# Layer 0 schedule: order of units within a batch, order of GpSimd's expert-matrix work, and the last normalisation of a batch carried into the next

A Trainium2 kernel in raw Bass, reviewed for correctness before it was run.

## The reference

~~~python
import numpy as np
import jax
import jax.numpy as jnp
def _softmax(x, axis=-1):
    return jax.nn.softmax(x, axis=axis)
def _gelu(x):
    return jax.nn.gelu(x, approximate=True)
def _silu(x):
    return jax.nn.silu(x)
def _sigmoid(x):
    return jax.nn.sigmoid(x)
def _layernorm(x, axis=-1, eps=1e-05):
    m = jnp.mean(x, axis=axis, keepdims=True)
    v = jnp.var(x, axis=axis, keepdims=True)
    return (x - m) / jnp.sqrt(v + eps)
def _scatter_add(tgt, idx, src, axis=0):
    return tgt.at[idx].add(src)
def _segment_sum(src, seg, n):
    return jax.ops.segment_sum(src, seg, n)
kernel_name = 'mk_prb_d2_jaxref_r4_11d51d'
def setup_inputs(seed: int=0):
    np.random.seed(seed)
    _w = jnp.asarray
    def _L0_attn_setup():
        import jax, jax.numpy as jnp
        import numpy as np
        DIM_Q = 256
        DIM_K = 256
        DIM_V = 256
        OUT_DIM = 256
        B, N = (4, 512)
        def _layer_norm(h, gamma, beta, eps=1e-05):
            mu = jnp.mean(h, axis=-1, keepdims=True)
            var = jnp.mean(jnp.square(h - mu), axis=-1, keepdims=True)
            return (h - mu) * jax.lax.rsqrt(var + eps) * gamma + beta
        key = jax.random.key(seed)
        ks = jax.random.split(key, 8)
        s_in = 1.0 / np.sqrt(DIM_Q)
        s_v = 1.0 / np.sqrt(DIM_V)
        return {'x': jax.random.normal(ks[0], (B, N, DIM_Q), dtype=jnp.float32), 'Wq': jax.random.normal(ks[1], (DIM_Q, DIM_K), dtype=jnp.float32) * s_in, 'Wk': jax.random.normal(ks[2], (DIM_Q, DIM_K), dtype=jnp.float32) * s_in, 'Wv': jax.random.normal(ks[3], (DIM_Q, DIM_V), dtype=jnp.float32) * s_in, 'Wfc': jax.random.normal(ks[4], (DIM_V, OUT_DIM), dtype=jnp.float32) * s_v, 'bfc': jax.random.normal(ks[5], (OUT_DIM,), dtype=jnp.float32) * 0.02, 'gamma': jnp.ones((DIM_V,), dtype=jnp.float32), 'beta': jnp.zeros((DIM_V,), dtype=jnp.float32)}
    _L0_attn_in = _L0_attn_setup()
    def _L0_ffn_setup():
        import jax, jax.numpy as jnp
        import numpy as np
        HIDDEN = 256
        INTER = 1024
        key = jax.random.key(seed)
        k1, k2, k3, k4, k5 = jax.random.split(key, 5)
        hidden_states = jax.random.normal(k1, (4, 512, HIDDEN), dtype=jnp.float32)
        W1 = jax.random.normal(k2, (HIDDEN, INTER), dtype=jnp.float32) * (1.0 / np.sqrt(HIDDEN))
        b1 = jax.random.normal(k3, (INTER,), dtype=jnp.float32) * 0.02
        W2 = jax.random.normal(k4, (INTER, HIDDEN), dtype=jnp.float32) * (1.0 / np.sqrt(INTER))
        b2 = jax.random.normal(k5, (HIDDEN,), dtype=jnp.float32) * 0.02
        return {'hidden_states': hidden_states, 'W1': W1, 'b1': b1, 'W2': W2, 'b2': b2}
    _L0_ffn_in = _L0_ffn_setup()
    def _L1_attn_setup():
        import jax, jax.numpy as jnp
        import numpy as np
        GROUP = 64
        MAX_REL = 32
        def _silu(x):
            return x * jax.nn.sigmoid(x)
        def _ln(x, w, b, eps=1e-05):
            m = x.mean(-1, keepdims=True)
            v = ((x - m) ** 2).mean(-1, keepdims=True)
            return (x - m) / jnp.sqrt(v + eps) * w + b
        def _rope(x):
            n, d = (x.shape[-2], x.shape[-1])
            half = d // 2
            pos = jnp.arange(n, dtype=x.dtype)
            inv_freq = 10000.0 ** (-jnp.arange(half, dtype=x.dtype) / half)
            sinusoid = pos[:, None] * inv_freq[None, :]
            sin, cos = (jnp.sin(sinusoid), jnp.cos(sinusoid))
            x1, x2 = (x[..., :half], x[..., half:])
            return jnp.concatenate([x1 * cos - x2 * sin, x2 * cos + x1 * sin], axis=-1)
        key = jax.random.key(seed)
        ks = jax.random.split(key, 8)
        B, N, D, QK, H = (4, 1024, 256, 64, 512)
        s = 0.02
        return {'x': jax.random.normal(ks[0], (B, N, D), dtype=jnp.float32), 'ln1_w': jnp.ones((D,), jnp.float32), 'ln1_b': jnp.zeros((D,), jnp.float32), 'Wqk': jax.random.normal(ks[1], (QK, D), jnp.float32) * s, 'bqk': jnp.zeros((QK,), jnp.float32), 'Wv': jax.random.normal(ks[2], (H, D), jnp.float32) * s, 'bv': jnp.zeros((H,), jnp.float32), 'Wg': jax.random.normal(ks[3], (H, D), jnp.float32) * s, 'bg': jnp.zeros((H,), jnp.float32), 'Wo': jax.random.normal(ks[4], (D, H), jnp.float32) * s, 'bo': jnp.zeros((D,), jnp.float32), 'ln2_w': jnp.ones((D,), jnp.float32), 'ln2_b': jnp.zeros((D,), jnp.float32), 'gamma': jax.random.normal(ks[5], (4, QK), jnp.float32) * 0.02, 'beta': jnp.zeros((4, QK), jnp.float32), 'pos_emb': jax.random.normal(ks[6], (2 * MAX_REL + 1,), jnp.float32)}
    _L1_attn_in = _L1_attn_setup()
    def _L1_ffn_setup():
        import jax, jax.numpy as jnp
        import numpy as np
        DIM = 256
        HID = 512
        E = 8
        K = 2
        R = 16
        B_, S_ = (2, 256)
        def _lora_in(xf, W, b, A, B):
            base = jnp.einsum('td,ehd->teh', xf, W)
            low = jnp.einsum('ter,ehr->teh', jnp.einsum('td,erd->ter', xf, A), B)
            return base + low + b
        def _lora_out(g, W, b, A, B):
            base = jnp.einsum('teh,edh->ted', g, W)
            low = jnp.einsum('ter,edr->ted', jnp.einsum('teh,erh->ter', g, A), B)
            return base + low + b
        key = jax.random.key(seed)
        ks = jax.random.split(key, 14)
        n = lambda k, shape, scale: jax.random.normal(k, shape, jnp.float32) * scale
        inp = {'x': jax.random.normal(ks[0], (B_, S_, DIM), jnp.float32), 'Wg': n(ks[1], (E, DIM), DIM ** (-0.5)), 'W1': n(ks[2], (E, HID, DIM), DIM ** (-0.5)), 'b1': jnp.zeros((E, HID), jnp.float32), 'A1': n(ks[3], (E, R, DIM), DIM ** (-0.5)), 'B1': n(ks[4], (E, HID, R), 0.01), 'W2': n(ks[5], (E, DIM, HID), HID ** (-0.5)), 'b2': jnp.zeros((E, DIM), jnp.float32), 'A2': n(ks[6], (E, R, HID), HID ** (-0.5)), 'B2': n(ks[7], (E, DIM, R), 0.01), 'W3': n(ks[8], (E, HID, DIM), DIM ** (-0.5)), 'b3': jnp.zeros((E, HID), jnp.float32), 'A3': n(ks[9], (E, R, DIM), DIM ** (-0.5)), 'B3': n(ks[10], (E, HID, R), 0.01)}
        return inp
    _L1_ffn_in = _L1_ffn_setup()
    _d = {'L0_attn_x': _L0_attn_in['x'], 'L0_attn_Wq': _L0_attn_in['Wq'], 'L0_attn_Wk': _L0_attn_in['Wk'], 'L0_attn_Wv': _L0_attn_in['Wv'], 'L0_attn_Wfc': _L0_attn_in['Wfc'], 'L0_attn_bfc': _L0_attn_in['bfc'], 'L0_attn_gamma': _L0_attn_in['gamma'], 'L0_attn_beta': _L0_attn_in['beta'], 'L0_ffn_W1': _L0_ffn_in['W1'], 'L0_ffn_b1': _L0_ffn_in['b1'], 'L0_ffn_W2': _L0_ffn_in['W2'], 'L0_ffn_b2': _L0_ffn_in['b2'], 'L1_attn_ln1_w': _L1_attn_in['ln1_w'], 'L1_attn_ln1_b': _L1_attn_in['ln1_b'], 'L1_attn_Wqk': _L1_attn_in['Wqk'], 'L1_attn_bqk': _L1_attn_in['bqk'], 'L1_attn_Wv': _L1_attn_in['Wv'], 'L1_attn_bv': _L1_attn_in['bv'], 'L1_attn_Wg': _L1_attn_in['Wg'], 'L1_attn_bg': _L1_attn_in['bg'], 'L1_attn_Wo': _L1_attn_in['Wo'], 'L1_attn_bo': _L1_attn_in['bo'], 'L1_attn_ln2_w': _L1_attn_in['ln2_w'], 'L1_attn_ln2_b': _L1_attn_in['ln2_b'], 'L1_attn_gamma': _L1_attn_in['gamma'], 'L1_attn_beta': _L1_attn_in['beta'], 'L1_attn_pos_emb': _L1_attn_in['pos_emb'], 'L1_ffn_Wg': _L1_ffn_in['Wg'], 'L1_ffn_W1': _L1_ffn_in['W1'], 'L1_ffn_b1': _L1_ffn_in['b1'], 'L1_ffn_A1': _L1_ffn_in['A1'], 'L1_ffn_B1': _L1_ffn_in['B1'], 'L1_ffn_W2': _L1_ffn_in['W2'], 'L1_ffn_b2': _L1_ffn_in['b2'], 'L1_ffn_A2': _L1_ffn_in['A2'], 'L1_ffn_B2': _L1_ffn_in['B2'], 'L1_ffn_W3': _L1_ffn_in['W3'], 'L1_ffn_b3': _L1_ffn_in['b3'], 'L1_ffn_A3': _L1_ffn_in['A3'], 'L1_ffn_B3': _L1_ffn_in['B3']}
    _x0 = _d['L0_attn_x']
    _d['L0_attn_x'] = jax.random.normal(jax.random.fold_in(jax.random.key(seed), 1), (4, 1024, 256), dtype=_x0.dtype)
    del _x0
    return _d
def reference(L0_attn_x, L0_attn_Wq, L0_attn_Wk, L0_attn_Wv, L0_attn_Wfc, L0_attn_bfc, L0_attn_gamma, L0_attn_beta, L0_ffn_W1, L0_ffn_b1, L0_ffn_W2, L0_ffn_b2, L1_attn_ln1_w, L1_attn_ln1_b, L1_attn_Wqk, L1_attn_bqk, L1_attn_Wv, L1_attn_bv, L1_attn_Wg, L1_attn_bg, L1_attn_Wo, L1_attn_bo, L1_attn_ln2_w, L1_attn_ln2_b, L1_attn_gamma, L1_attn_beta, L1_attn_pos_emb, L1_ffn_Wg, L1_ffn_W1, L1_ffn_b1, L1_ffn_A1, L1_ffn_B1, L1_ffn_W2, L1_ffn_b2, L1_ffn_A2, L1_ffn_B2, L1_ffn_W3, L1_ffn_b3, L1_ffn_A3, L1_ffn_B3):
    def _L0_attn_ref(x, Wq, Wk, Wv, Wfc, bfc, gamma, beta):
        import jax, jax.numpy as jnp
        import numpy as np
        DIM_Q = 256
        DIM_K = 256
        DIM_V = 256
        OUT_DIM = 256
        B, N = (4, 512)
        def _layer_norm(h, gamma, beta, eps=1e-05):
            mu = jnp.mean(h, axis=-1, keepdims=True)
            var = jnp.mean(jnp.square(h - mu), axis=-1, keepdims=True)
            return (h - mu) * jax.lax.rsqrt(var + eps) * gamma + beta
        q = jnp.einsum('bnd,dk->bnk', x, Wq)
        k = jnp.einsum('bnd,dk->bnk', x, Wk)
        v = jnp.einsum('bnd,dv->bnv', x, Wv)
        scale = 1.0 / np.sqrt(DIM_K)
        scores = jnp.einsum('bnk,bmk->bnm', q, k) * scale
        n = x.shape[1]
        causal = jnp.tril(jnp.ones((n, n), dtype=bool))
        scores = jnp.where(causal, scores, -jnp.inf)
        att = jax.nn.softmax(scores, axis=-1)
        out = jnp.einsum('bnm,bmv->bnv', att, v)
        out = _layer_norm(out + v, gamma, beta)
        return jnp.einsum('bnv,vo->bno', out, Wfc) + bfc
    def _L0_ffn_ref(hidden_states, W1, b1, W2, b2):
        import jax, jax.numpy as jnp
        import numpy as np
        HIDDEN = 256
        INTER = 1024
        h = jax.nn.relu(jnp.einsum('bsh,hi->bsi', hidden_states, W1) + b1)
        return jnp.einsum('bsi,ih->bsh', h, W2) + b2
    def _L1_attn_ref(x, ln1_w, ln1_b, Wqk, bqk, Wv, bv, Wg, bg, Wo, bo, ln2_w, ln2_b, gamma, beta, pos_emb):
        import jax, jax.numpy as jnp
        import numpy as np
        GROUP = 64
        MAX_REL = 32
        def _silu(x):
            return x * jax.nn.sigmoid(x)
        def _ln(x, w, b, eps=1e-05):
            m = x.mean(-1, keepdims=True)
            v = ((x - m) ** 2).mean(-1, keepdims=True)
            return (x - m) / jnp.sqrt(v + eps) * w + b
        def _rope(x):
            n, d = (x.shape[-2], x.shape[-1])
            half = d // 2
            pos = jnp.arange(n, dtype=x.dtype)
            inv_freq = 10000.0 ** (-jnp.arange(half, dtype=x.dtype) / half)
            sinusoid = pos[:, None] * inv_freq[None, :]
            sin, cos = (jnp.sin(sinusoid), jnp.cos(sinusoid))
            x1, x2 = (x[..., :half], x[..., half:])
            return jnp.concatenate([x1 * cos - x2 * sin, x2 * cos + x1 * sin], axis=-1)
        b, n, d = x.shape
        G = GROUP
        x = _ln(x, ln1_w, ln1_b)
        qk = _silu(x @ Wqk.T + bqk)
        v = _silu(x @ Wv.T + bv)
        heads = qk[..., None, :] * gamma + beta
        quad_q, lin_q, quad_k, lin_k = (heads[..., i, :] for i in range(4))
        quad_q, lin_q, quad_k, lin_k = map(_rope, (quad_q, lin_q, quad_k, lin_k))
        g = n // G
        rs = lambda t: t.reshape(b, g, G, t.shape[-1])
        qq, lq, qkk, lk, vg = map(rs, (quad_q, lin_q, quad_k, lin_k, v))
        idx = jnp.arange(G)
        dist = jnp.clip(jnp.abs(idx[:, None] - idx[None, :]), 0, MAX_REL)
        bias = pos_emb[dist]
        quad_att = jnp.einsum('bgid,bgjd->bgij', qq, qkk) / G + bias
        attn = jax.nn.relu(quad_att) ** 2
        quad_out = jnp.einsum('bgij,bgje->bgie', attn, vg)
        lin_kv = jnp.einsum('bgnd,bgne->bde', lk, vg) / n
        lin_out = jnp.einsum('bgnd,bde->bgne', lq, lin_kv)
        qo = quad_out.reshape(b, n, -1)
        lo = lin_out.reshape(b, n, -1)
        gate = _silu(x @ Wg.T + bg)
        out = gate * (qo + lo)
        out = out @ Wo.T + bo
        return _ln(out, ln2_w, ln2_b)
    def _L1_ffn_ref(x, Wg, W1, b1, A1, B1, W2, b2, A2, B2, W3, b3, A3, B3):
        import jax, jax.numpy as jnp
        import numpy as np
        DIM = 256
        HID = 512
        E = 8
        K = 2
        R = 16
        B_, S_ = (2, 256)
        def _lora_in(xf, W, b, A, B):
            base = jnp.einsum('td,ehd->teh', xf, W)
            low = jnp.einsum('ter,ehr->teh', jnp.einsum('td,erd->ter', xf, A), B)
            return base + low + b
        def _lora_out(g, W, b, A, B):
            base = jnp.einsum('teh,edh->ted', g, W)
            low = jnp.einsum('ter,edr->ted', jnp.einsum('teh,erh->ter', g, A), B)
            return base + low + b
        orig_shape = x.shape
        xf = x.reshape(-1, x.shape[-1])
        scores = jax.nn.softmax(xf @ Wg.T, axis=-1)
        expert_weights, expert_indices = jax.lax.top_k(scores, K)
        expert_weights = expert_weights / expert_weights.sum(-1, keepdims=True)
        gates = (jax.nn.one_hot(expert_indices, E, dtype=xf.dtype) * expert_weights[..., None]).sum(axis=1)
        h1 = _lora_in(xf, W1, b1, A1, B1)
        h3 = _lora_in(xf, W3, b3, A3, B3)
        g = jax.nn.silu(h1) * h3
        y_e = _lora_out(g, W2, b2, A2, B2)
        y = jnp.einsum('te,ted->td', gates, y_e)
        return y.reshape(orig_shape)
    x = L0_attn_x
    xn = _layernorm(x, axis=-1)
    x = x + _L0_attn_ref(xn, L0_attn_Wq, L0_attn_Wk, L0_attn_Wv, L0_attn_Wfc, L0_attn_bfc, L0_attn_gamma, L0_attn_beta) + _L0_ffn_ref(xn, L0_ffn_W1, L0_ffn_b1, L0_ffn_W2, L0_ffn_b2)
    xn = _layernorm(x, axis=-1)
    x = x + _L1_attn_ref(xn, L1_attn_ln1_w, L1_attn_ln1_b, L1_attn_Wqk, L1_attn_bqk, L1_attn_Wv, L1_attn_bv, L1_attn_Wg, L1_attn_bg, L1_attn_Wo, L1_attn_bo, L1_attn_ln2_w, L1_attn_ln2_b, L1_attn_gamma, L1_attn_beta, L1_attn_pos_emb) + _L1_ffn_ref(xn, L1_ffn_Wg, L1_ffn_W1, L1_ffn_b1, L1_ffn_A1, L1_ffn_B1, L1_ffn_W2, L1_ffn_b2, L1_ffn_A2, L1_ffn_B2, L1_ffn_W3, L1_ffn_b3, L1_ffn_A3, L1_ffn_B3)
    return x
_drawn_inputs = setup_inputs
def setup_inputs(seed=0):
    import zlib
    import numpy as np
    out = dict(_drawn_inputs(seed))
    spreads = {'L0_attn_gamma': (1.0, 0.2),
     'L0_attn_beta': (0.0, 0.1),
     'L1_attn_ln1_w': (1.0, 0.2),
     'L1_attn_ln1_b': (0.0, 0.1),
     'L1_attn_bqk': (0.0, 2.0),
     'L1_attn_bv': (0.0, 0.1),
     'L1_attn_bg': (0.0, 0.1),
     'L1_attn_bo': (0.0, 0.8),
     'L1_attn_ln2_w': (1.0, 0.2),
     'L1_attn_ln2_b': (0.0, 0.275),
     'L1_attn_beta': (0.0, 2.0),
     'L1_ffn_b1': (0.0, 0.328),
     'L1_ffn_b2': (0.0, 0.368),
     'L1_ffn_b3': (0.0, 0.352)}
    factors = {'L0_ffn_b1': 3.359,
     'L1_attn_Wqk': 48.499,
     'L1_attn_gamma': 45.801,
     'L1_ffn_A1': 5.904,
     'L1_ffn_B1': 5.857,
     'L1_ffn_A2': 6.156,
     'L1_ffn_B2': 6.155,
     'L1_ffn_A3': 6.221,
     'L1_ffn_B3': 6.161,
     'L1_attn_pos_emb': 6.132}
    for name, (base, spread) in spreads.items():
        noise = np.random.default_rng([zlib.crc32(name.encode()), seed]).standard_normal(out[name].shape)
        drawn = base * np.exp(spread * noise) if base else spread * noise
        out[name] = jnp.asarray(drawn.astype(out[name].dtype))
    for name, factor in factors.items():
        out[name] = (out[name] * factor).astype(out[name].dtype)
    return out
~~~

## The kernel before

This version passed the check below.

Parts that the change does not touch are left out, as marked.

~~~python
import numpy as np
import concourse.bass as bass
from concourse import mybir
from contextlib import ExitStack
F32 = mybir.dt.float32
I32 = mybir.dt.int32
F32R = mybir.dt.float32r
ALU = mybir.AluOpType
ACT = mybir.ActivationFunctionType
AX = mybir.AxisListType
P = 128
BATCH, SEQ, DIM = 4, 1024, 256
TOKENS = BATCH * SEQ
TPB = SEQ // P
TILES = TOKENS // P
DC = DIM // P
INTER = 1024
IC = INTER // P
E, HID, R, TOPK = 8, 512, 16, 2
HC = HID // P
EXPERT = 3 * DC * HID
BIASES = 2 * HID + DIM
PIECE = 32
STACK = 3 * PIECE
QK, H1, GROUP, MAXREL = 64, 512, 64, 32
EC = H1 // P
SLOTS_T = TOKENS * TOPK // P + E
SLOTS = SLOTS_T * P
EPS = 1e-5
MASKED = -3.0e38
# ... lines 31 to 34 left out
    ROWS1[_name] = (ROWS1_N, _length)
    ROWS1_N += _length
def units_of_batch():
    order = [("XT", 0), ("XT", 1), ("VV", 0), ("XT", 2), ("VV", 1), ("XT", 3), ("PT", 0), ("PT", 2), ("VV", 2),
             ("VV", 3), ("PT", 1), ("PT", 3), ("S", 0), ("S", 1)]
    for i in range(TPB):
        if i < 2:
            first = [("W1", 4 * i + n) for n in range(2)]
            second = [("W1", 4 * i + n) for n in range(2, 4)]
        elif i < 4:
            first, second = [("W2", 2 * (i - 2))], [("W2", 2 * (i - 2) + 1)]
        else:
            first, second = [("W1", 2 * i)], [("W1", 2 * i + 1)]
        if i < 6:
            first = [("ET", i)] + first
            second = second + [("EP", 2 * i), ("EP", 2 * i + 1)]
        if 1 <= i < 7:
            first = first + [("EL", 2 * i - 2), ("EL", 2 * i - 1)]
        order += first + [("TP", i)]
        if i + 2 < TPB:
            order.append(("S", i + 2))
        if i:
            order.append(("LT", i - 1))
        order += second + [("AV", i)]
        if i:
            order.append(("FC", i - 1))
    order += [("W2", 4), ("W2", 5), ("LT", TPB - 1), ("W2", 6), ("W2", 7), ("FC", TPB - 1)]
    return order
def hold(engine, passed, semaphore, value):
    engine.wait_ge(semaphore, value)
    engine.sem_inc(passed, 1)
def t_uses(unit):
    kind, n = unit
    if kind == "TP":
        return n // 4 + 1
    return 1 if kind in ("XT", "LT", "ET", "EP") else 0
def high_parts(unit):
    kind, n = unit
    if kind == "TP":
        return n // 4 + 1
    return 1 if kind in ("XT", "PT", "VV", "LT", "EL") else 0
def normed_rows(order):
    out = []
    for at, (kind, n) in enumerate(order):
        if kind == "AV":
            out.append(("attn", n))
        elif kind in ("W2", "FC") and ("FC" if kind == "W2" else "W2", n) in order[:at]:
            out.append(("x1", n))
    return out
def g_uses(unit):
    return 1 if unit[0] in ("PT", "VV", "AV", "FC", "W1", "W2", "EP") else 0
def numbered(order, uses):
    at, out = 0, {}
    for u in order:
        out[u] = at
        at += uses(u)
    return out, at
def build(nc, io, out):
    ctx = ExitStack()
    dram = {}
    def sb(name, shape, dt=F32, at=ctx):
        return at.enter_context(nc.sbuf_tensor(name, shape, dt))
    def sem(name):
        return ctx.enter_context(nc.semaphore(name))
    with ctx:
        bank = [ctx.enter_context(nc.psum_tensor(f"bank{i}", [P, 512], F32)) for i in range(4, 8)]
        wide = [ctx.enter_context(nc.psum_tensor(f"wide{i}", [P, 1024], F32)) for i in range(2)]
# ... lines 102 to 107 left out
        scr = {
            "x1": nc.dram_tensor("x1_scratch", [TOKENS, DIM], F32).ap(),
            "xn1": nc.dram_tensor("xn1_scratch", [TOKENS, DIM], F32).ap(),
            "x2": nc.dram_tensor("x2_scratch", [TOKENS // 2, DIM], F32).ap(),
            "xs": nc.dram_tensor("slot_rows_scratch", [SLOTS, DIM], F32).ap(),
            "ys": nc.dram_tensor("slot_results_scratch", [SLOTS, DIM], F32).ap(),
            "experts": nc.dram_tensor("experts_scratch", [E, P, 2, EXPERT], F32).ap(),
# ... lines 115 to 129 left out
        with ExitStack() as held:
            keep["experts"] = sb("expert_ring", [P, 2, 2, EXPERT], F32R, held)
            keep["expert_bias"] = sb("expert_bias", [P, 2, BIASES], F32, held)
            keep["expert_in"] = [held.enter_context(nc.semaphore(f"expert_in{i}")) for i in range(2)]
# ... lines 134 to 136 left out
VPRE, VN = 5, 68
def layer0(nc, io, keep, scr, psum):
    ctx = ExitStack()
    def sb(name, shape, dt=F32):
        return ctx.enter_context(nc.sbuf_tensor(name, shape, dt))
    def sem(name):
        return ctx.enter_context(nc.semaphore(name))
    ORDER = units_of_batch()
    T_AT, T_N = numbered(ORDER, t_uses)
    G_AT, G_N = numbered(ORDER, g_uses)
    H_AT, H_N = numbered(ORDER, high_parts)
    assert T_N % 2 == 0 and G_N % 2 == 0
    T, G, S = psum["T"], psum["G"], psum["S"]
    ident = keep["ident"]
    with ctx:
# ... lines 152 to 252 left out
        def _(sp):
            def load_matrix(b, j):
# ... lines 255 to 261 left out
                for part in range(3):
                    sp.dma_start(rawA[PIECE * part:PIECE * part + R, j % 2, 0:DIM if m < 2 else HID],
                                 io["L1_ffn_A" + name][bass.ds(e, 1)].rearrange("e r n -> (e r) n")).then_inc(arrived, 16)
                sp.dma_start(rawB[:, j % 2, 0:k, :],
                             io["L1_ffn_B" + name][bass.ds(e, 1)].rearrange("e (c p) r -> p (e c) r", p=P)
# ... lines 267 to 272 left out
            def store(b):
                sp.wait_ge(var1_ready, TPB * b + TPB)
                sp.dma_start(x1_b[bass.ds(b, 1)].rearrange("o p t d -> p (o t) d"), x_half(b)).then_inc(x1_stored, 16)
                sp.wait_ge(xn1_ready, TPB * b + TPB)
                sp.dma_start(xn1_b[bass.ds(b, 1)].rearrange("o p t d -> p (o t) d"), xn1[:]).then_inc(xn1_stored, 16)
            sp.dma_start(xb[:, 0, :, :], x_b[0]).then_inc(x_in, 16)
            sp.dma_start(ident[:], io["ident"]).then_inc(attn_w_in, 16)
            sp.dma_start(wq0, io["L0_attn_Wq"].rearrange("(c p) k -> p c k", p=P)).then_inc(attn_w_in, 16)
# ... lines 281 to 295 left out
            load_matrix(0, 1)
            def batch(b, last):
                if not last:
                    sp.wait_ge(var_ready, b + 1)
                    sp.wait_ge(x1_stored, 16 * b + 16)
                    sp.dma_start(x_half(b + 1), x_b[bass.ds(b + 1, 1)].rearrange("o p t d -> p (o t) d")).then_inc(x_in, 16)
                else:
                    sp.wait_ge(half_ready, 4)
# ... lines 304 to 306 left out
                for j in range(6):
                    if not last or j < 4:
                        sp.wait_ge(*taken_g(b, ("EP", 2 * j + 1)))
                        load_matrix(b, j + 2)
                    store_matrix(b, j)
# ... lines 312 to 315 left out
            batch(BATCH - 1, True)
            sp.wait_ge(matrix_out, 16 * (6 * BATCH + 1))
            sp.wait_ge(zeroed, 16)
            sp.wait_ge(x1_stored, 16 * BATCH + 16)
            sp.wait_ge(xn1_stored, 16 * BATCH + 16)
        @block.gpsimd
        def _(pool):
            tt = nc.gpsimd.tensor_tensor
            steps = [0]
            def factors(b, j):
                def own(ins):
                    steps[0] += 1
                    ins.then_inc(p_step, 1)
                    hold(pool, p_held, p_step, 18 * b + steps[0])
                i, k, w = j % 2, DC if j % 3 == 2 else HC, HID if j % 3 == 2 else DIM
                hold(pool, p_held, matrix_in[i], 80 * (3 * b + j // 2 + 1))
                nc.gpsimd.tensor_copy(partsA[:, i, 0:w], rawA[:, i, 0:w])
                own(nc.gpsimd.tensor_copy(highB[:, 0:k, :], rawB[:, i, 0:k, :]))
                pieces = partsB[:, i, 0:k, :].rearrange("p c (s w) -> p c s w", w=PIECE)
                nc.gpsimd.tensor_copy(pieces[:, :, 0:2, 0:R], highB[:, 0:k, :].unsqueeze(2).to_broadcast([P, k, 2, R]))
                own(tt(pieces[:, :, 2, 0:R], rawB[:, i, 0:k, :], highB[:, 0:k, :], ALU.subtract))
                low = slice(PIECE, 2 * PIECE)
                own(tt(partsA[low, i, 0:w], rawA[low, i, 0:w], partsA[low, i, 0:w], ALU.subtract))
                pool.sem_inc(factors_ready, 1)
            def rstd(b):
# ... lines 341 to 347 left out
            pool.wait_ge(ffn_high, 1)
            tt(w1[:, 1, :, :], w10, w1[:, 0, :, :], ALU.subtract).then_inc(ffn_split, 1)
            pool.wait_ge(ffn_high, 2)
            tt(w2[:, 1, :, :], w20, w2[:, 0, :, :], ALU.subtract).then_inc(ffn_split, 1)
            pool.wait_ge(ffn_split, 2)
            pool.wait_ge(attn_split, 3)
            def batch(b, last):
                steps[0] = 0
                factors(b, 0)
                factors(b, 1)
                for t in range(TPB):
                    pool.wait_ge(xn_ready, TPB * b + t + 1)
                    xs = xb[:, bass.ds(b % 2, 1), t, :].rearrange("p o d -> p (o d)")
                    tt(xs, xs, crow[:], ALU.add).then_inc(bias_added, 1)
                for kind, n in normed_rows(ORDER):
                    if kind == "attn":
                        pool.wait_ge(avar_ready, TPB * b + n + 1)
                        tt(rsa[:, n % 2:n % 2 + 1], vea[:, n % 2:n % 2 + 1], half[:, 0:1], ALU.pow).then_inc(arstd_ready, 1)
                        if n == 0 and last:
                            pool.wait_ge(x1_stored, 16 * BATCH)
                            nc.gpsimd.memset(xb[:, BATCH % 2, :, :], 0.0).then_inc(half_ready, 1)
                        if n == 5 and not last:
                            rstd(b + 1)
                        if n + 2 < 6:
                            factors(b, n + 2)
                        if n < 6:
                            for k in (2 * n, 2 * n + 1):
                                pool.wait_ge(*is_high(b, ("EL", k)))
                                tt(fold_part(k, 1), fold[:, k % 2, :], fold_part(k, 0), ALU.subtract).then_inc(matrix_ready, 1)
                    else:
                        pool.wait_ge(var1_ready, TPB * b + n + 1)
                        tt(rs1[:, n:n + 1], ve1[:, n:n + 1], half[:, 0:1], ALU.pow).then_inc(rstd1_ready, 1)
            pool.sem_inc(matrix_ready, 2)
            with pool.Fori(0, BATCH - 1) as b:
                batch(b, False)
            batch(BATCH - 1, True)
        @block.tensor
        def _(pe):
            mm, tr = nc.tensor.matmul, nc.tensor.transpose
            def times(o, stationary, moving, first, last):
                for q, (i, j) in enumerate(((0, 0), (0, 1), (1, 0))):
                    ins = mm(o, stationary(i), moving(j), start=(first and q == 0), stop=(last and q == 2))
                return ins
            pe.wait_ge(attn_w_in, 48)
            for n, w in enumerate((wq0, wk0)):
                for kc in range(DC):
                    for c in range(DC):
                        last = tr(S[n][:, (kc * DC + c) * P:(kc * DC + c + 1) * P], w[:, c, kc * P:(kc + 1) * P], ident[:])
                last.then_inc(wT_done, 1)
            pe.wait_ge(wT_copied, 2)
            for c in range(DC):
# ... lines 399 to 408 left out
            with pe.Fori(0, BATCH) as b:
# ... lines 410 to 417 left out
                for u in ORDER:
# ... lines 419 to 426 left out
                    elif kind == "PT":
                        c2, h = n // 2, n % 2
                        pe.wait_ge(*taken_t(b, ("XT", 2 * h + 1)))
                        o, done = g_bank(u)
                        for c in range(DC):
# ... lines 432 to 434 left out
                    elif kind == "VV":
                        if n == 0:
                            pe.wait_ge(attn_split, 3)
                        pe.wait_ge(*taken_t(b, ("XT", n)))
                        o, done = g_bank(u)
                        for t in range(2):
# ... lines 441 to 508 left out
                    elif kind == "EP":
                        j, c = n // 2, n % 2
                        A, BT = partsA[0:STACK, j % 2, :], partsBT[0:STACK, :]
# ... lines 512 to 532 left out
        def _(act):
# ... lines 534 to 548 left out
            with act.Fori(0, BATCH) as b:
                def bank(u, k=0, g=False):
                    i, n = g_use(b, u, 0) if g else t_use(b, u, k, 0)
                    act.wait_ge((g_done if g else t_done)[i], n)
# ... lines 553 to 558 left out
                for u in ORDER:
                    kind, n = u
                    if kind == "XT":
                        copy(xnT[:, 0, :, 2 * n * P:(2 * n + 2) * P],
                             bank(u)[:].rearrange("p (c t) -> p c t", c=DC)).then_inc(high_ready, 1)
                    elif kind == "PT":
                        copy(pT[:, 0, n // 2, (n % 2) * 512:(n % 2 + 1) * 512], bank(u, g=True)[:]).then_inc(high_ready, 1)
                    elif kind == "VV":
                        copy(v[:, 0, 2 * n:2 * n + 2, :].rearrange("p t d -> p (t d)"), bank(u, g=True)[:]).then_inc(high_ready, 1)
                    elif kind == "S" and n < 2:
                        exp(n)
                    elif kind == "AV" and n + 2 < TPB:
                        exp(n + 2)
                    elif kind == "TP":
# ... lines 573 to 578 left out
                    elif kind == "W1":
                        o, bias = bank(u, g=True), cols[:, 4 + n % IC:5 + n % IC]
                        act.wait_ge(hid_low, 2 * IC * b + n + 1)
                        nc.scalar.activation(hT[:, 0, n % IC, :], o[:], ACT.Relu, bias=bias)
                        nc.scalar.activation(hid[:, n % 2, :], o[:], ACT.Relu, bias=bias).then_inc(taken_g(b, u)[0], 1)
                    elif kind == "ET":
                        w = DIM if n % 3 == 2 else HID
                        copy(partsBT[0:STACK, 0:w], bank(u)[0:STACK, 0:w]).then_inc(taken_t(b, u)[0], 1)
                    elif kind == "EP":
                        act.wait_ge(matrix_ready, 12 * b + n + 1)
                        copy(fold[:, n % 2, :], bank(u)[:]).then_inc(taken_t(b, u)[0], 1)
                    elif kind == "EL":
                        act.wait_ge(*taken_g(b, ("EP", n)))
                        if n % 2 == 0:
                            act.wait_ge(matrix_out, 16 * (6 * b + n // 2 + 1))
                        copy(fold_part(n, 0), fold[:, n % 2, :]).then_inc(high_ready, 1)
        @block.vector
        def _(dve):
            tt, ts = nc.vector.tensor_tensor, nc.vector.tensor_scalar
            steps = [0]
            def own(ins, b=None):
                steps[0] += 1
                ins.then_inc(v_step, 1)
                hold(dve, v_held, v_step, steps[0] if b is None else VPRE + VN * b + steps[0])
            def statistics(nb, tiles):
                for t in tiles:
                    last = nc.vector.bn_stats(st[:, t, :], xb[:, bass.ds(nb % 2, 1), t, :].rearrange("p o d -> p (o d)"))
                return last
            def variances(b, last):
                own(last, b)
                for t in range(TPB):
                    last = nc.vector.bn_aggr(mv[:, t, :], st[:, t, :])
                own(last, b)
                ts(ve[:], mv[:, :, 1], EPS, None, ALU.add).then_inc(var_ready, 1)
            def normalise(nb, tiles):
                dve.wait_ge(rstd_ready, nb + 1)
                for t in tiles:
                    ts(xn[:, t, :], xb[:, bass.ds(nb % 2, 1), t, :].rearrange("p o d -> p (o d)"), mv[:, t, 0:1],
                       rs[:, t:t + 1], ALU.subtract, ALU.mult).then_inc(xn_ready, 1)
            hold(dve, v_held, x_in, 16)
            variances(None, statistics(0, range(TPB)))
            normalise(0, range(TPB))
            dve.wait_ge(const_in, 96)
            dve.wait_ge(attn_w_in, 48)
            for c in range(DC):
                last = ts(beta_rows[:, c, :], ident[:], 0.0, cols[:, 2 + c:3 + c], ALU.mult, ALU.add)
            last.then_inc(beta_spread, 1)
            own(tt(crow[:], rows[:, 0, :], rows[:, 1, :], ALU.add))
            dve.wait_ge(wqk_high, 1)
            tt(wqk[:, 1, :, :].rearrange("p c d -> p (c d)"), G[0][:], wqk[:, 0, :, :].rearrange("p c d -> p (c d)"),
               ALU.subtract).then_inc(wqk_split, 1)
            dve.wait_ge(pre_done, 2)
            tt(crow[:], crow[:], G[1][:, 0:DIM], ALU.add).then_inc(attn_split, 1)
            for c in range(DC):
                last = ts(wfc0[:, c, :], wfc0[:, c, :], cols[:, c:c + 1], None, ALU.mult)
            nc.vector.tensor_copy(wv[:, 0, :, :], wv0)
            own(last)
            own(nc.vector.tensor_copy(wfc[:, 0, :, :], wfc0))
            tt(wv[:, 1, :, :], wv0, wv[:, 0, :, :], ALU.subtract).then_inc(attn_split, 1)
            tt(wfc[:, 1, :, :], wfc0, wfc[:, 0, :, :], ALU.subtract).then_inc(attn_split, 1)
            assert steps[0] == VPRE, steps[0]
            def batch(b, last_batch):
                steps[0] = 0
                def x_tile(t):
                    return xb[:, bass.ds(b % 2, 1), t, :].rearrange("p o d -> p (o d)")
                def low(parts, o, u, k=0, g=False):
                    dve.wait_ge(*is_high(b, u, k))
                    tt(parts(1), o, parts(0), ALU.subtract).then_inc(taken_g(b, u)[0] if g else taken_t(b, u, k)[0], 1)
                def g_full(u):
                    i, n = g_use(b, u, 0)
                    dve.wait_ge(g_done[i], n)
                    return G[i]
                def x1_whole(n):
                    own(nc.vector.bn_stats(st1[:, n % 2, :], x_tile(n)), b)
                    own(nc.vector.bn_aggr(mv1[:, n, :], st1[:, n % 2, :]), b)
                    ts(ve1[:, n:n + 1], mv1[:, n, 1:2], EPS, None, ALU.add).then_inc(var1_ready, 1)
                def normalise1(n):
                    if n == 0:
                        hold(dve, v_held, xn1_stored, 16 * b + 16)
                    dve.wait_ge(rstd1_ready, TPB * b + n + 1)
                    ts(xn1[:, n, :], x_tile(n), mv1[:, n, 0:1], rs1[:, n:n + 1],
                       ALU.subtract, ALU.mult).then_inc(xn1_ready, 1)
                for u in ORDER:
                    kind, n = u
                    if kind == "XT":
                        low(lambda i: xnT[:, i, :, 2 * n * P:(2 * n + 2) * P],
                            T[t_use(b, u, 0, 0)[0]][:].rearrange("p (c t) -> p c t", c=DC), u)
                    elif kind == "PT":
                        low(lambda i: pT[:, i, n // 2, (n % 2) * 512:(n % 2 + 1) * 512], G[G_AT[u] % 2][:], u, g=True)
                    elif kind == "VV":
                        low(lambda i: v[:, i, 2 * n:2 * n + 2, :].rearrange("p t d -> p (t d)"), G[G_AT[u] % 2][:], u, g=True)
                    elif kind == "S":
                        i = n % 2
                        dve.wait_ge(s_done, TPB * b + n + 1)
                        diag = S[i][:, n * P:(n + 1) * P]
                        own(tt(diag, diag, mask[:], ALU.add), b)
                        own(nc.vector.reduce_max(mx[:, i:i + 1], S[i][:, 0:(n + 1) * P], AX.X), b)
                        ts(nmx[:, i:i + 1], mx[:, i:i + 1], -1.0 / 16.0, None, ALU.mult).then_inc(max_ready, 1)
                    elif kind == "TP":
                        for k in range(n // 4 + 1):
                            m0, m1 = 4 * k, min(n + 1, 4 * k + 4)
                            low(lambda i: prT[:, i, m0:m1, :].rearrange("p m q -> p (m q)"),
                                T[(T_AT[u] + k) % 2][:, 0:(m1 - m0) * P], u, k)
                    elif kind == "AV":
                        i = n % 2
                        o = g_full(u)
                        own(nc.vector.reciprocal(rinv[:, i:i + 1], rsum[:, n % 4:n % 4 + 1]), b)
                        nc.vector.scalar_tensor_tensor(out=res[:], in0=o[:, 0:DIM], scalar=rinv[:, i:i + 1],
                                                       in1=v[:, 0, n, :], op0=ALU.mult, op1=ALU.add).then_inc(taken_g(b, u)[0], 1)
                        hold(dve, v_held, *taken_g(b, u))
                        own(tt(res[:], res[:], v[:, 1, n, :], ALU.add), b)
                        own(nc.vector.bn_stats(sta[:, i, :], res[:]), b)
                        own(nc.vector.bn_aggr(mva[:, i, :], sta[:, i, :]), b)
                        ts(vea[:, i:i + 1], mva[:, i, 1:2], EPS, None, ALU.add).then_inc(avar_ready, 1)
                        dve.wait_ge(arstd_ready, TPB * b + n + 1)
                        ts(res[:], res[:], mva[:, i, 0:1], rsa[:, i:i + 1], ALU.subtract, ALU.mult).then_inc(ln_ready, 1)
                        if 2 <= n < 6 and not last_batch:
                            if n == 2:
                                hold(dve, v_held, x_in, 16 * b + 32)
                                hold(dve, v_held, xn_ready, TPB * b + TPB)
                            last = statistics(b + 1, (2 * n - 4, 2 * n - 3))
                            if n == 5:
# ... lines 701 to 703 left out
                    elif kind in ("W2", "FC"):
                        o = g_full(u)
                        other = ("FC" if kind == "W2" else "W2", n)
                        second = ORDER.index(other) < ORDER.index(u)
                        if second:
                            dve.wait_ge(*taken_g(b, other))
                        else:
                            dve.wait_ge(bias_added, TPB * b + n + 1)
                        tt(x_tile(n), x_tile(n), o[:, 0:DIM], ALU.add).then_inc(taken_g(b, u)[0], 1)
                        if second:
                            hold(dve, v_held, *taken_g(b, u))
                            x1_whole(n)
                    elif kind == "W1":
                        dve.wait_ge(*taken_g(b, u))
                        tt(hT[:, 1, n % IC, :], hid[:, n % 2, :], hT[:, 0, n % IC, :], ALU.subtract).then_inc(hid_low, 1)
                    elif kind == "EP":
                        o = g_full(u)
                        dve.wait_ge(*taken_t(b, u))
                        tt(fold[:, n % 2, :], fold[:, n % 2, :], o[:], ALU.add).then_inc(taken_g(b, u)[0], 1)
                    if not last_batch and u == ("FC", 6):
                        hold(dve, v_held, *taken_t(b, ("TP", 7), 1))
                        normalise(b + 1, range(0, 4))
                    if not last_batch and u == ("W2", 4):
                        normalise(b + 1, range(4, TPB))
                    if u == ("W2", 5):
                        for t in range(4):
                            normalise1(t)
                    if u == ("W2", 6):
                        normalise1(4)
                    if u == ("W2", 7):
                        normalise1(5)
                        normalise1(6)
                normalise1(7)
                own(tt(varn[:], mv1[:, :, 1], rs1[:], ALU.mult), b)
                own(tt(keep["varn"][:, bass.ds(TPB * b, TPB)], varn[:], rs1[:], ALU.mult), b)
                assert last_batch or steps[0] == VN, steps[0]
            dve.sem_inc(hid_low, 2)
            with dve.Fori(0, BATCH - 1) as b:
                batch(b, False)
            batch(BATCH - 1, True)
def route(nc, io, keep, scr, psum):
    ctx = ExitStack()
    def sb(name, shape, dt=F32):
        return ctx.enter_context(nc.sbuf_tensor(name, shape, dt))
    def sem(name):
        return ctx.enter_context(nc.semaphore(name))
    T, S = psum["T"], psum["S"]
    CNT = psum["G"][0]
    ident = keep["ident"]
    wv1, wg1, wqk1, wo1, rout = keep["wv1"], keep["wg1"], keep["wqk1"], keep["wo1"], keep["rout"]
    cols, row = keep["cols1"], keep["rows1"]
    with ctx:
        raw = sb("raw1", [P, 3, EC, DIM])
        rawqk = sb("rawqk", [QK + E, DIM])
        posb = sb("posb", [P, 2 * MAXREL + 1])
        band = sb("band", [P, MAXREL + 1, P])
        spread = sb("spread", [P, DC, P])
        xt = sb("xt", [P, 2, TPB, DIM])
        xT = sb("xT", [P, 2, 2, DC, P])
        logit = sb("logit", [P, TILES, E])
        top = sb("top", [P, TILES, 8])
        topi = sb("topi", [P, TILES, 8], mybir.dt.uint32)
        before, ones, iota8, iotaT = (sb("before", [P, P]), sb("ones", [P, P]), sb("iota8", [P, E]),
                                      sb("iotaT", [P, SLOTS_T + 8]))
        first, second, both = (sb(n, [P, TILES, E]) for n in ("chosen1", "chosen2", "chosen"))
        idx = sb("idx", [P, TOPK, TILES])
        diff = sb("diff", [P, TILES])
# ... lines 771 to 813 left out
        def _(pool):
            nc.gpsimd.memset(half[:], -0.5).then_inc(varn_ready, 1)
            pool.wait_ge(varn_ready, 2)
            nc.gpsimd.tensor_tensor(keep["r2"][:], keep["varn"][:], half[:], ALU.pow).then_inc(r2_ready, 1)
        def logit_bank(n):
            return S[n // 2 % 2][:, n % 2 * 512:n % 2 * 512 + 2 * E]
# ... lines 820 to 829 left out
        def _(pe):
# ... lines 831 to 882 left out
            mm(CNT[:, 0:TILES * E], before[:], bo, start=True, stop=True)
            mm(CNT[:, TILES * E:2 * TILES * E], ones[:], bo, start=True, stop=True).then_inc(counted, 1)
        @block.scalar
        def _(act):
# ... lines 887 to 912 left out
        def _(dve):
            steps = [0]
            tt, ts = nc.vector.tensor_tensor, nc.vector.tensor_scalar
            def own(ins):
                steps[0] += 1
                ins.then_inc(v_step, 1)
                dve.wait_ge(v_step, steps[0])
            ts(keep["varn"][:], keep["varn"][:], EPS, None, ALU.add).then_inc(varn_ready, 1)
            dve.wait_ge(r_in, 16 * (1 + len(ROWS1)))
            for c in range(DC):
# ... lines 923 to 948 left out
            own(last)
            tt(diff[:], top[:, :, 0], top[:, :, 1], ALU.subtract).then_inc(diff_ready, 1)
            for k in range(TOPK):
                last = nc.vector.tensor_copy(idx[:, k, :], topi[:, :, k])
# ... lines 953 to 956 left out
            own(last)
            tt(both[:], first[:], second[:], ALU.add).then_inc(chosen, 1)
            dve.wait_ge(counted, 1)
            tc = CNT[:, TILES * E:2 * TILES * E].rearrange("p (t e) -> p t e", e=E)
# ... lines 961 to 996 left out
VB = (46, 79)
GB = 6
# ... lines 999 to 1006 left out
class Products:
    def __init__(self, order, taker, banks, done, taken):
        self.order = [u for u in order if u[0] in taker]
        assert len(self.order) % banks == 0
# ... lines 1011 to 1025 left out
def attention(nc, io, keep, scr, psum, b0, out):
# ... lines 1027 to 1029 left out
    def sb(name, shape, dt=F32):
        return ctx.enter_context(nc.sbuf_tensor(name + tag, shape, dt))
    def sem(name):
        return ctx.enter_context(nc.semaphore(name + tag))
    NB = 2
    ORDER = attention_units()
    T_AT, T_N = numbered(ORDER, lambda u: 1 if u[0] in ("UT", "HT") else 0)
    T = psum["T"]
# ... lines 1038 to 1043 left out
    with ctx:
# ... lines 1045 to 1088 left out
        def _(sp):
# ... lines 1090 to 1092 left out
            with sp.Fori(0, NB) as b:
                if last_half:
                    sp.wait_ge(z_stored, 16 * b + 16)
                    sp.dma_start(zx[:], x2_b[bass.ds(b, 1)].rearrange("o p t d -> p (o t) d")).then_inc(z_in, 16)
                sp.wait_ge(rotated, b + 1)
                sp.dma_start(u[:], xn1_b[bass.ds(b + b0, 1)].rearrange("o p t d -> p (o t) d")).then_inc(xn_in, 16)
                sp.wait_ge(stored, 16 * b + 16)
                sp.dma_start(x[:], x1_b[bass.ds(b + b0, 1)].rearrange("o p t d -> p (o t) d")).then_inc(x_in, 16)
                if last_half:
                    sp.wait_ge(z_ready, b + 1)
                    sp.dma_start(out_b[bass.ds(b, 1)].rearrange("o p t d -> p (o t) d"), zx[:]).then_inc(z_stored, 16)
                sp.wait_ge(x_ready, b + 1)
                to = out_b if last_half else x2_b
# ... lines 1106 to 1111 left out
        def _(pool):
            def index(k, t):
                return bass.IndirectOffsetOnAxis(ap=keep["slot"][:, k, t:t + 1], axis=0)
            def load(t):
                pool.dma_start(ring[:, t % 4, :], scr["xn1"][t * P:(t + 1) * P, :]).then_inc(ring_in[t % 4], 16)
            def scatter(t):
                pool.wait_ge(ring_in[t % 4], 16 * (t // 4 + 1))
                for k in range(TOPK):
                    nc.gpsimd.indirect_dma_start(out=scr["xs"], out_offset=index(k, t), in_=ring[:, t % 4, :],
                                                 in_offset=None, bounds_check=SLOTS - 1).then_inc(moved[t % 4], 16)
            def gather(t):
                for k in range(TOPK):
# ... lines 1124 to 1255 left out
        def _(dve):
            steps = [0]
            tt, ts, stt = nc.vector.tensor_tensor, nc.vector.tensor_scalar, nc.vector.scalar_tensor_tensor
            V_N = VB[last_half]
            def own(ins):
                steps[0] += 1
                ins.then_inc(v_step, 1)
                hold(dve, v_held, v_step, V_N * b + steps[0])
            nc.vector.memset(headT[QK:, 1, :], 0.0)
# ... lines 1265 to 1267 left out
            with dve.Fori(0, NB) as b:
# ... lines 1269 to 1281 left out
                for t in range(TPB):
                    ts(u[:, t, :], u[:, t, :], keep["r2"][:, bass.ds(TPB * (b + b0) + t, 1)], None,
                       ALU.mult).then_inc(u_ready, 1)
                for un in ORDER:
                    kind, n = un
# ... lines 1287 to 1317 left out
                    elif kind == "AT":
# ... lines 1319 to 1322 left out
                        stt(out=attw[:], in0=o.rearrange("p (t i) -> p t i", i=P), scalar=1.0 / GROUP, in1=biased,
                            op0=ALU.mult, op1=ALU.add).then_inc(by_dve, 1)
                        dve.wait_ge(*pr.is_taken(b, un))
                        own(stt(out=attw[:], in0=attw[:], scalar=0.0, in1=same, op0=ALU.max, op1=ALU.mult))
                        tt(att[:, 4 * n:4 * n + 4, :], attw[:], attw[:], ALU.mult).then_inc(att_ready, 1)
                    elif kind == "OO":
                        dve.wait_ge(*pr.is_taken(b, ("GA", n)))
                        tt(oT[:, n % EC, :], o, gT[:, n % 2, :], ALU.mult).then_inc(by_dve, 1)
                    elif kind == "YY":
                        i = n % 2
# ... lines 1333 to 1336 left out
                        if n == TPB - 1 and last_half:
                            hold(dve, v_held, moved[1], 32 * TPB * (b + 1))
                        ts(vey[:, i:i + 1], mvy[:, i, 1:2], EPS, None, ALU.add).then_inc(var_ready, 1)
                        if n:
                            own(finish(n - 1))
# ... lines 1342 to 1359 left out
def moe(nc, io, keep, scr, psum):
    ctx = ExitStack()
    def sb(name, shape, dt=F32):
        return ctx.enter_context(nc.sbuf_tensor(name, shape, dt))
    def sem(name):
        return ctx.enter_context(nc.semaphore(name))
    B = psum["T"] + psum["G"]
    W = [w[:, k:k + 512] for w in psum["S"] for k in (0, 512)]
    T = B[0:2]
    YB = [B[2][:, 0:DIM], B[3][:, 0:DIM]]
    H = [(W[0], W[1]), (W[2], W[3])]
    ident, experts, table = keep["ident"], keep["experts"], keep["tile_expert"]
    brow = keep["expert_bias"]
    RING = 8
    with ctx:
# ... lines 1375 to 1393 left out
        ROUNDS = SLOTS_T // RING
# ... lines 1395 to 1404 left out
        def _(sp):
# ... lines 1406 to 1409 left out
            def step(s, r, k, last):
                if not last:
                    sp.wait_ge(xt_done, s + 1)
                    sp.dma_start(xs[:, k, :], xs_d[bass.ds(s + RING, 1)].rearrange("o p d -> p (o d)")).then_inc(x_in[k], 16)
                sp.wait_ge(y_taken, s + 1 + 2)
                sp.dma_start(ys_d[bass.ds(s, 1)].rearrange("o p d -> p (o d)"), y[:, k, :]).then_inc(y_out[k], 16)
            every_tile(sp, step)
            for k in range(RING):
# ... lines 1418 to 1500 left out
        def _(dve):
# ... lines 1502 to 1504 left out
            def low(parts, bank, high, taken, s):
                dve.wait_ge(high, s + 1)
                flat = [parts[i].rearrange("p c q -> p (c q)") for i in range(2)]
                tt(flat[1], bank, flat[0], ALU.subtract).then_inc(taken, 1)
            def rows(s, k):
                low([xT[:, k % 2, i, :, :] for i in range(2)], T[0][:, 0:DIM], x_high, xt_taken, s)
# ... lines 1511 to 1516 left out
            def gate(s, k, e):
# ... lines 1518 to 1521 left out
                dve.wait_ge(s_ready, s + 1)
                tt(g[:, i, :], h1[:, i, :], h3[:, i, :], ALU.mult).then_inc(g_ready, 1)
            dve.sem_inc(h_taken, 2)
            dve.sem_inc(y_taken, 2)
# ... lines 1526 to 1564 left out
_INS = [
# ... lines 1566 to 1573 left out
_OUTS = [((BATCH, SEQ, DIM), "float32")]
def kernel(**inputs):
# ... lines 1576 to 1585 left out
    for n, a in {**data, **laid, **constants()}.items():
        a = np.ascontiguousarray(a)
        arrays[f"in_{n}"] = a
        io[n] = nc.dram_tensor(f"in_{n}", a.shape, mybir.dt.from_np(a.dtype), kind="ExternalInput").ap()
    out = nc.dram_tensor("out_0_dram", (BATCH, SEQ, DIM), F32, kind="ExternalOutput").ap()
# ... lines 1591 to 1594 left out
~~~

## The change

The change shortens stalls in layer 0. The second group of W1 and W2 products now goes ahead of the LT transpose, so TensorE has work while the layer norm of the previous row tile finishes. GpSimd subtracts the folded expert parts before it prepares the next factors, because SP and ScalarE wait on those parts. VectorE no longer waits at the end of a batch for the last reciprocal deviation: row 7 and the `varn` products run after `("XT", 3)` of the next batch, with batch 0 peeled off and the last batch finishing its own.

~~~diff
--- before.py
+++ after.py
@@ -52,11 +52,12 @@
             first = first + [("EL", 2 * i - 2), ("EL", 2 * i - 1)]
         order += first + [("TP", i)]
         if i + 2 < TPB:
             order.append(("S", i + 2))
+        order += [u for u in second if u[0] != "EP"]
         if i:
             order.append(("LT", i - 1))
-        order += second + [("AV", i)]
+        order += [u for u in second if u[0] == "EP"] + [("AV", i)]
         if i:
             order.append(("FC", i - 1))
     order += [("W2", 4), ("W2", 5), ("LT", TPB - 1), ("W2", 6), ("W2", 7), ("FC", TPB - 1)]
     return order
@@ -367,14 +368,14 @@
                             pool.wait_ge(x1_stored, 16 * BATCH)
                             nc.gpsimd.memset(xb[:, BATCH % 2, :, :], 0.0).then_inc(half_ready, 1)
                         if n == 5 and not last:
                             rstd(b + 1)
-                        if n + 2 < 6:
-                            factors(b, n + 2)
                         if n < 6:
                             for k in (2 * n, 2 * n + 1):
                                 pool.wait_ge(*is_high(b, ("EL", k)))
                                 tt(fold_part(k, 1), fold[:, k % 2, :], fold_part(k, 0), ALU.subtract).then_inc(matrix_ready, 1)
+                        if n + 2 < 6:
+                            factors(b, n + 2)
                     else:
                         pool.wait_ge(var1_ready, TPB * b + n + 1)
                         tt(rs1[:, n:n + 1], ve1[:, n:n + 1], half[:, 0:1], ALU.pow).then_inc(rstd1_ready, 1)
             pool.sem_inc(matrix_ready, 2)
@@ -598,9 +599,9 @@
             steps = [0]
             def own(ins, b=None):
                 steps[0] += 1
                 ins.then_inc(v_step, 1)
-                hold(dve, v_held, v_step, steps[0] if b is None else VPRE + VN * b + steps[0])
+                hold(dve, v_held, v_step, steps[0] if b is None else VPRE - 2 + VN * b + steps[0])
             def statistics(nb, tiles):
                 for t in tiles:
                     last = nc.vector.bn_stats(st[:, t, :], xb[:, bass.ds(nb % 2, 1), t, :].rearrange("p o d -> p (o d)"))
                 return last
@@ -636,10 +637,20 @@
             own(nc.vector.tensor_copy(wfc[:, 0, :, :], wfc0))
             tt(wv[:, 1, :, :], wv0, wv[:, 0, :, :], ALU.subtract).then_inc(attn_split, 1)
             tt(wfc[:, 1, :, :], wfc0, wfc[:, 0, :, :], ALU.subtract).then_inc(attn_split, 1)
             assert steps[0] == VPRE, steps[0]
-            def batch(b, last_batch):
-                steps[0] = 0
+            def normalise1(of, n):
+                if n == 0:
+                    hold(dve, v_held, xn1_stored, 16 * of + 16)
+                dve.wait_ge(rstd1_ready, TPB * of + n + 1)
+                ts(xn1[:, n, :], xb[:, bass.ds(of % 2, 1), n, :].rearrange("p o d -> p (o d)"), mv1[:, n, 0:1],
+                   rs1[:, n:n + 1], ALU.subtract, ALU.mult).then_inc(xn1_ready, 1)
+            def finish_xn1(b, of):
+                normalise1(of, TPB - 1)
+                own(tt(varn[:], mv1[:, :, 1], rs1[:], ALU.mult), b)
+                own(tt(keep["varn"][:, bass.ds(TPB * of, TPB)], varn[:], rs1[:], ALU.mult), b)
+            def batch(b, first_batch, last_batch):
+                steps[0] = 2 if first_batch else 0
                 def x_tile(t):
                     return xb[:, bass.ds(b % 2, 1), t, :].rearrange("p o d -> p (o d)")
                 def low(parts, o, u, k=0, g=False):
                     dve.wait_ge(*is_high(b, u, k))
@@ -651,14 +662,8 @@
                 def x1_whole(n):
                     own(nc.vector.bn_stats(st1[:, n % 2, :], x_tile(n)), b)
                     own(nc.vector.bn_aggr(mv1[:, n, :], st1[:, n % 2, :]), b)
                     ts(ve1[:, n:n + 1], mv1[:, n, 1:2], EPS, None, ALU.add).then_inc(var1_ready, 1)
-                def normalise1(n):
-                    if n == 0:
-                        hold(dve, v_held, xn1_stored, 16 * b + 16)
-                    dve.wait_ge(rstd1_ready, TPB * b + n + 1)
-                    ts(xn1[:, n, :], x_tile(n), mv1[:, n, 0:1], rs1[:, n:n + 1],
-                       ALU.subtract, ALU.mult).then_inc(xn1_ready, 1)
                 for u in ORDER:
                     kind, n = u
                     if kind == "XT":
                         low(lambda i: xnT[:, i, :, 2 * n * P:(2 * n + 2) * P],
@@ -726,22 +731,24 @@
                     if not last_batch and u == ("W2", 4):
                         normalise(b + 1, range(4, TPB))
                     if u == ("W2", 5):
                         for t in range(4):
-                            normalise1(t)
+                            normalise1(b, t)
                     if u == ("W2", 6):
-                        normalise1(4)
+                        normalise1(b, 4)
                     if u == ("W2", 7):
-                        normalise1(5)
-                        normalise1(6)
-                normalise1(7)
-                own(tt(varn[:], mv1[:, :, 1], rs1[:], ALU.mult), b)
-                own(tt(keep["varn"][:, bass.ds(TPB * b, TPB)], varn[:], rs1[:], ALU.mult), b)
+                        normalise1(b, 5)
+                        normalise1(b, 6)
+                    if u == ("XT", 3) and not first_batch:
+                        finish_xn1(b, b - 1)
                 assert last_batch or steps[0] == VN, steps[0]
+                if last_batch:
+                    finish_xn1(b, b)
             dve.sem_inc(hid_low, 2)
-            with dve.Fori(0, BATCH - 1) as b:
-                batch(b, False)
-            batch(BATCH - 1, True)
+            batch(0, True, False)
+            with dve.Fori(1, BATCH - 1) as b:
+                batch(b, False, False)
+            batch(BATCH - 1, False, True)
 def route(nc, io, keep, scr, psum):
     ctx = ExitStack()
     def sb(name, shape, dt=F32):
         return ctx.enter_context(nc.sbuf_tensor(name, shape, dt))
~~~

## The check

The check is the build for the chip, then a run in the instruction-level simulator with its race detector on. The run must end, and the outputs must be finite and agree with the reference within bounds. The ways it can end:

A. it passes
B. a data race: two accesses to the same memory (SBUF, PSUM or DRAM) that nothing orders, a PSUM bank conflict among them
C. a semaphore race: a wait that different increments can meet, or an increment or clear that is not ordered with a wait and can change what the wait sees
D. deadlock or hang: instructions wait on each other for ever, whether the build finds the cycle, the simulator stops, or the run times out
E. NaN or inf turns up in an output or on the way
F. wrong values: finite, but they differ from the reference by more than the check allows
G. a read of memory that was never written or still holds another tile's data, or an access out of bounds
H. the build refuses the kernel: no space, an operand or instruction that the hardware rules do not allow, or a check of the builder such as low-precision accumulation
I. the chip stops the program with an error

## The review, before the run

**xb half read late (highest risk).** `finish_xn1(b, b - 1)` reads `xb[:, (b-1)%2, 7]` during batch b, the half that SP refills with x(b+1).
- The head waits in SP's batch, `var_ready, b + 1` and `x1_stored, 16 * b + 16`, do not cover this read.
- The cover is `store(b-1)`, which waits `xn1_ready, TPB * b + TPB` (its own index shifted by one). The call site of `store` is not shown. The `x1_stored` wait can only be met if `store(b-1)` precedes it in SP's program, and both halves of `store` are one function. The refill is therefore ordered behind the read.
- In the last batch GpSimd zeroes `xb[:, 0]`, which holds x1 of batch 2. `x1_stored` alone would not cover the read of row 7. The memset also follows `avar_ready` ≥ 25, which VectorE raises at AV 0, after XT 3 and two completed `own` steps. Safe.

**rs1, mv1, varn.** GpSimd rewrites `rs1` for batch b only after `var1_ready` ≥ 8b+1. VectorE raises that in `x1_whole(0)`, long after XT 3, and `mv1` is rewritten in the same place. Both `varn` products are held by `own`, so the same-engine read-after-write, which the Trainium skill's VectorE page says needs a semaphore, is kept. The last batch calls `finish_xn1(b, b)`, so columns 24 to 31 of `keep["varn"]` are written.

**xn1.** Row 7 of batch b-1 is written before the store of b-1 can start. Batch b's row 0 holds on `xn1_stored` ≥ 16b+16. No increment comes early.

**v_step.**
- The prologue leaves 5. Batch 0 starts `steps` at 2, so its first wait is 5-2+3 = 6. It has 66 steps, ends at `steps` 68 = VN, and the total is 71.
- Batch 1 first waits for 3+68+1 = 72, which is exact. Batches 1 and 2 contain the two deferred steps and again give 68.
- Batch 3 starts at 3+204+1 = 208 after 5+66+68+68 = 207. Exact.

**Deadlock through SP.** SP now blocks in `store(b)` until VectorE reaches XT 3 of batch b+1. Up to there VectorE needs XT 0–3 and VV 0–1, which depend on `xn` (normalised in batch b), TensorE and ScalarE. x(b+1) was loaded in SP's batch b. `rstd1_ready` 8(b+1) is GpSimd's last act in batch b. No cycle.

**GpSimd order.** At attn n it now waits for EL 2n and 2n+1 (ScalarE, i = n+1) before `factors(b, n+2)`.
- ET n+2 needs those factors only at i = n+2. ET n+1, which precedes EL 2n in ScalarE's order, needs the factors made at attn n-1. The chain always goes back.
- The `matrix_out` wait of EL 2n needs the store of matrix n-1, so only EL parts of attn n-1.
- `p_step` stays at 18 per batch. `partsA` and `partsB` are overwritten later than before, still after `avar_ready` of n, which follows EP 2n+1.

**Unit order.** W1 and W2 use neither T banks nor `high_parts`, and LT uses no G bank. The T, G and high numberings are therefore the same as before.
- LT(i-1) still precedes AV(i), which overwrites the single `res`, and FC(i-1).
- EP still follows the second W units. AV, W2 and FC keep their mutual order, so `normed_rows` is unchanged.
- `hid` reuse still goes through `hid_low`. W1 8 still follows W2 3.
- TensorE, ScalarE and VectorE walk the same ORDER, and the visible waits point to earlier units.

**Builder.** `Fori(1, BATCH - 1)` gives b = 1, 2 if the end is exclusive, as the existing `Fori(0, BATCH - 1)` plus a separate last batch shows. `(b - 1) % 2` is never negative, and `TPB * of` reaches 8 at most in the loop. `b is None` treats 0 correctly.

**Numerics.** No arithmetic, shape or dtype changes.

The least trusted place is the deferred read of the old `xb` half, because its protection lies in the unseen position of `store(b)`.

A 88%, B 4%, C 1%, D 3%, E 0.5%, F 1%, G 0.5%, H 1.5%, I 0.5%

Forecast: A.

## The result

The version passed the check.

## Which parts matter

Each of these was run through the same check:

- the change without its part at lines 56 to 58 (from `if i:`) of the kernel before: passed the check

## Why

The version passes because each of its three moves keeps the orderings that the code relies on, and the deferred read of the old `xb` half is covered by semaphores already in the code.

**Step counts on `v_step`.** The prologue leaves 5. A full batch has 68 held steps: 16 in S, 32 in AV, 2 for the next batch's variances, 16 in `x1_whole` and 2 in `finish_xn1`. Batch 0 lacks the last 2, so `steps[0] = 2 if first_batch else 0` and `VPRE - 2` belong together.
- Its first wait is for 5 - 2 + 3 = 6, and it ends at 71.
- Batch 1 starts at 72 and batch 3 at 208.
- With `VPRE` left as it was, batch 0 would first wait for 8 while only 6 increments had been issued, and VectorE would hang (not run).

**The old half of `xb`.** `finish_xn1(b, b - 1)` reads row 7 of half (b-1)%2 while batch b runs, and SP refills that half with x(b+1).
- `store(b - 1)` waits for `xn1_ready` ≥ 8(b-1)+8 = 8b, which needs the deferred row.
- SP's wait on `x1_stored` ≥ 16b+16 needs b stores beyond the first 16. The final wait, `16 * BATCH + 16`, points to that same initial 16. So `store(b - 1)` stands before the refill in SP's program.
- The memset in the last batch waits for `x1_stored` ≥ 64, which does not cover the read. It also stands behind `avar_ready` ≥ 25, which VectorE raises after XT 3.

**`mv1`, `rs1`, `varn`.** `mv1` and `rs1` are rewritten only from `x1_whole(0)` on, at W2 0. XT 3 comes before that, and both `varn` products pass through `own`. A call to `finish_xn1` placed after W2 0 would stand behind the rewrite of row 0 of `mv1`, and VectorE would never reach it: ET 2, listed ahead of W2 0, needs a matrix that SP loads only after `store(b - 1)`, so the kernel would hang (not run).

**GpSimd.** At attn n it now waits for EL 2n and 2n+1, in group i = n+1, before `factors(b, n + 2)`, whose user ET n+2 is in group n+2. ET n+1, listed ahead of EL 2n, uses factors made at attn n-1, or at the start of the batch for n = 0. If ET n+2 stood ahead of EL 2n, GpSimd would wait for an EL behind a unit that waits for GpSimd (not run).

**Unit order.** LT uses a T bank and no G bank, and the moved W1 and W2 use G, no T and have no high part. Every numbering therefore stays as it was. LT i-1 still precedes AV i, which rewrites `res`. The version with the old unit order also passed, so the other two moves do not depend on this one.

**Not settled.** The GpSimd move and the deferral were not run apart from each other. The place where `store` is called is inferred from counts, not read. No run shows whether the kernel became faster.

## On a chip

The run shows values and ordering in the simulator; nothing shown measures the stalls this change aims at. The Trainium skill's SBUF page says a VectorE instruction with two SBUF inputs contends with a GpSimd instruction that reads SBUF. Moving GpSimd's subtractions may therefore shift waiting on a chip rather than remove it.

## The review in hindsight

The forecast was right. Two steps decided it. One was the `v_step` count carried over the peeled batch: 6, 71, 72, 207, 208. The other was the argument that the `x1_stored` wait "can only be met if `store(b-1)` precedes it in SP's program". The second turned an unseen call site into a conclusion from visible numbers, and it was rightly named the least trusted place.

One passage is loose. It quotes `xn1_ready, TPB * b + TPB` for `store(b-1)` and only adds "(its own index shifted by one)". The number is 8(b-1)+8 = 8b, the eighth row of batch b-1. Written out, it shows directly that the wait includes the deferred row.

The claim that the T, G and high numberings stay the same follows from `t_uses`, `g_uses` and `high_parts`. The run with the old unit order does not test it.

## What to carry to other kernels

When the tail of one trip moves into the next, list every buffer the tail reads and find the first later writer of each. Here that meant a DMA refill, a memset, the next batch's statistics and GpSimd's next `rs1`. Recount semaphore steps for the peeled first trip, the middle trips and the last trip, since the first trip lacks the carried steps. When units change place in a shared order, check that each bank's users keep their mutual order, and that each new wait points to a unit which does not need the waiter's later work.
